# A change to a kernel

A Trainium2 kernel in Tile. Each change is traced through the code before it is run; then its result is given, and at the end why.

## The kernel

This version passes the check below.

~~~python
from contextlib import ExitStack
import concourse.bass as bass
import concourse.tile as tile
from concourse import mybir
from concourse.masks import make_identity
from concourse._compat import with_exitstack
F32 = mybir.dt.float32
AF = mybir.ActivationFunctionType
ALU = mybir.AluOpType
AX = mybir.AxisListType
PSUM = bass.MemoryType.PSUM
@with_exitstack
def kernel_body(
    ctx: ExitStack,
    tc: tile.TileContext,
    x: bass.AP,
    cond: bass.AP,
    context: bass.AP,
    ln_gamma: bass.AP,
    ln_beta: bass.AP,
    Wq: bass.AP,
    Wk: bass.AP,
    Wv: bass.AP,
    router_W: bass.AP,
    router_b: bass.AP,
    e_w1: bass.AP,
    e_b1: bass.AP,
    e_w2: bass.AP,
    e_b2: bass.AP,
    gate_w1: bass.AP,
    gate_b1: bass.AP,
    gate_w2: bass.AP,
    gate_b2: bass.AP,
    out_w: bass.AP,
    out_b: bass.AP,
    out: bass.AP,
):
    nc = tc.nc
    P = 128
    B, T, H = x.shape
    CT = context.shape[1]
    E, C3, RH = e_w1.shape
    KH = H // P
    NT = T // P
    RC = RH // P
    NE = E * RC
    NCH = NE + H // P
    G0 = E * RH
    R0 = G0 + H
    WC = R0 + E
    SC = CT + E
    LN_EPS = 1e-5
    SCALE = float(H) ** -0.5
    const = ctx.enter_context(tc.tile_pool(name="const", bufs=1))
    setup = ctx.enter_context(tc.tile_pool(name="setup", bufs=2))
    xpool = ctx.enter_context(tc.tile_pool(name="xpool", bufs=4))
    work = ctx.enter_context(tc.tile_pool(name="work", bufs=2))
    hpool = ctx.enter_context(tc.tile_pool(name="hpool", bufs=4))
    ps_h = ctx.enter_context(tc.tile_pool(name="ps_h", bufs=2, space=PSUM))
    ps_m = ctx.enter_context(tc.tile_pool(name="ps_m", bufs=2, space=PSUM))
    ps_o = ctx.enter_context(tc.tile_pool(name="ps_o", bufs=2, space=PSUM))
    def misc(name):
        return ps_m.tile([P, 512], F32, tag="m", name=name)
    x_sb = {}
    def load_x(b):
        x_sb[b] = xpool.tile([P, NT, H], F32, tag="x", name=f"x_{b}")
        nc.sync.dma_start(x_sb[b], x[b].rearrange("(t p) d -> p t d", p=P))
    def rows_of(w):
        return w.rearrange("(k p) n -> p k n", p=P)
    def weight(src, name, eng):
        t = const.tile([P, src.shape[0] // P, src.shape[1]], F32, tag=name, name=name)
        eng.dma_start(t, rows_of(src))
        return t
    ctx_sb = const.tile([P, B * CT // P, H], F32, tag="ctx_sb", name="ctx_sb")
    nc.sync.dma_start(ctx_sb, context.flatten_outer_dims().rearrange("(t p) d -> p t d", p=P))
    load_x(0)
    wv_sb = weight(Wv, "wv_sb", nc.scalar)
    wk_sb = weight(Wk, "wk_sb", nc.scalar)
    wq_sb = weight(Wq, "wq_sb", nc.scalar)
    NR = NE + 3 * KH + E * KH
    rows = const.tile([NR, P], F32, tag="rows", name="rows")
    r = 0
    for src, n in (
        (e_b1.rearrange("e (c p) -> (e c) p", p=P), NE),
        (gate_b1.rearrange("(c p) -> c p", p=P), KH),
        (ln_gamma.rearrange("(c p) -> c p", p=P), KH),
        (ln_beta.rearrange("(c p) -> c p", p=P), KH),
        (e_b2.rearrange("e (c p) -> (e c) p", p=P), E * KH),
    ):
        nc.sync.dma_start(rows[r : r + n, :], src)
        r += n
    cond_sb = const.tile([B, H], F32, tag="cond_sb", name="cond_sb")
    nc.sync.dma_start(cond_sb, cond)
    w1 = const.tile([P, 2 * KH, WC], F32, tag="w1", name="w1")
    for lo in (KH, 0):
        sl = slice(lo * P, (lo + KH) * P)
        for e in range(E):
            nc.gpsimd.dma_start(
                w1[:, lo : lo + KH, e * RH : (e + 1) * RH], rows_of(e_w1[e, sl, :])
            )
        nc.gpsimd.dma_start(w1[:, lo : lo + KH, G0:R0], rows_of(gate_w1[sl, :]))
        nc.gpsimd.dma_start(w1[:, lo : lo + KH, R0:WC], rows_of(router_W[sl, :]))
    anchor = slice(2 * H, 3 * H)
    rwc = const.tile([P, KH, E], F32, tag="rwc", name="rwc")
    nc.scalar.dma_start(rwc, rows_of(router_W[anchor, :]))
    def row_to_all(src, name):
        t = const.tile([P, src.shape[0]], F32, tag=name, name=name)
        nc.scalar.dma_start(t, src.partition_broadcast(P))
        return t
    rb_bc = row_to_all(router_b, "rb_bc")
    gb2_bc = row_to_all(gate_b2, "gb2_bc")
    ob_bc = row_to_all(out_b, "ob_bc")
    ow_sb = weight(out_w, "ow_sb", nc.scalar)
    gw2_sb = weight(gate_w2, "gw2_sb", nc.scalar)
    ident = const.tile([P, P], F32, tag="ident", name="ident")
    make_identity(nc, ident)
    eps_t = const.tile([P, 1], F32, tag="eps_t", name="eps_t")
    nc.vector.memset(eps_t, LN_EPS)
    cols = const.tile([P, NR], F32, tag="cols", name="cols")
    pt = misc("pt_rows")
    nc.tensor.transpose(pt[:, :NR], rows, ident[:NR, :NR])
    nc.vector.tensor_copy(cols, pt[:, :NR])
    b1_c = cols[:, :NCH]
    gamma_c = cols[:, NCH : NCH + KH]
    beta_c = cols[:, NCH + KH : NCH + 2 * KH]
    b2_c = cols[:, NCH + 2 * KH :]
    condT = const.tile([P, KH, B], F32, tag="condT", name="condT")
    pt = misc("pt_cond")
    for k in range(KH):
        nc.tensor.transpose(pt[:, k * B : (k + 1) * B], cond_sb[:, k * P : (k + 1) * P], ident[:B, :B])
    nc.vector.tensor_copy(condT.rearrange("p k b -> p (k b)"), pt[:, : KH * B])
    ctxT = const.tile([P, KH, B * CT], F32, tag="ctxT", name="ctxT")
    for k in range(KH):
        pt = misc(f"pt_ctx_{k}")
        for t in range(B * CT // P):
            nc.tensor.transpose(pt[:, t * P : (t + 1) * P], ctx_sb[:, t, k * P : (k + 1) * P], ident)
        nc.vector.tensor_copy(ctxT[:, k, :], pt)
    wqT = const.tile([P, KH, H], F32, tag="wqT", name="wqT")
    for k in range(KH):
        pt = misc(f"pt_wq_{k}")
        for i in range(KH):
            nc.tensor.transpose(pt[:, i * P : (i + 1) * P], wq_sb[:, i, k * P : (k + 1) * P], ident)
        nc.vector.tensor_copy(wqT[:, k, :], pt[:, :H])
    def project(w_sb, src, evacuate, name):
        for m in range(KH):
            ps = misc(f"ps_{name}_{m}")
            for k in range(KH):
                nc.tensor.matmul(
                    ps[:, : B * CT],
                    w_sb[:, k, m * P : (m + 1) * P],
                    src[:, k, :],
                    start=(k == 0),
                    stop=(k == KH - 1),
                )
            evacuate(m, ps[:, : B * CT])
    vT = const.tile([P, KH, B * CT], F32, tag="vT", name="vT")
    kT = const.tile([P, KH, B * CT], F32, tag="kT", name="kT")
    project(wv_sb, ctxT, lambda m, ps: nc.scalar.copy(vT[:, m, :], ps), "v")
    project(wk_sb, ctxT, lambda m, ps: nc.vector.tensor_copy(kT[:, m, :], ps), "k")
    mr = const.tile([P, KH, B, SC], F32, tag="mr", name="mr")
    def keep_m(m, ps):
        nc.vector.tensor_copy(mr[:, m, :, :CT], ps.rearrange("p (b c) -> p b c", c=CT))
        nc.gpsimd.tensor_copy(
            mr[:, m, :, CT:], w1[:, m, R0:WC].unsqueeze(1).to_broadcast([P, B, E])
        )
    project(wqT, kT, keep_m, "m")
    S = {}
    def normalize(b):
        xb = x_sb[b]
        st = work.tile([P, NT, nc.vector.BN_STATS_DIM], F32, tag="st", name=f"st_{b}")
        mv = work.tile([P, NT, nc.vector.BN_AGGR_DIM], F32, tag="mv", name=f"mv_{b}")
        for t in range(NT):
            nc.vector.bn_stats(st[:, t, :], xb[:, t, :])
            nc.vector.bn_aggr(mv[:, t, :], st[:, t, :])
        sd = work.tile([P, NT], F32, tag="sd", name=f"sd_{b}")
        nc.scalar.activation(sd, mv[:, :, 1], AF.Sqrt, bias=eps_t)
        rstd = work.tile([P, NT], F32, tag="rstd", name=f"rstd_{b}")
        nc.vector.reciprocal(rstd, sd)
        xn = work.tile([P, NT, H], F32, tag="xn", name=f"xn_{b}")
        for t in range(NT):
            nc.vector.tensor_scalar(
                xn[:, t, :], xb[:, t, :], mv[:, t, 0:1], rstd[:, t : t + 1], ALU.subtract, ALU.mult
            )
        S["xn", b] = xn
    def transpose_x(b):
        xn = S.pop(("xn", b))
        nxT = work.tile([P, KH, T], F32, tag="nxT", name=f"nxT_{b}")
        for k in range(KH):
            pt = misc(f"pt_x_{b}_{k}")
            for t in range(NT):
                nc.tensor.transpose(pt[:, t * P : (t + 1) * P], xn[:, t, k * P : (k + 1) * P], ident)
            nc.vector.tensor_scalar(
                nxT[:, k, :], pt, gamma_c[:, k : k + 1], beta_c[:, k : k + 1], ALU.mult, ALU.add
            )
        S["nxT", b] = nxT
    def scores(b):
        nxT = S["nxT", b]
        ps = misc(f"ps_s_{b}")[:, : NT * SC].rearrange("p (t c) -> p t c", c=SC)
        for t in range(NT):
            for k in range(KH):
                nc.tensor.matmul(
                    ps[:, t, :],
                    nxT[:, k, t * P : (t + 1) * P],
                    mr[:, k, b, :],
                    start=(k == 0),
                    stop=(k == KH - 1),
                )
        mx = work.tile([P, NT], F32, tag="mx", name=f"mx_{b}")
        nc.vector.tensor_reduce(mx, ps[:, :, :CT], AX.X, ALU.max)
        nmx = work.tile([P, NT], F32, tag="nmx", name=f"nmx_{b}")
        nc.vector.tensor_scalar_mul(nmx, mx, -SCALE)
        lg = work.tile([P, NT, E], F32, tag="lg", name=f"lg_{b}")
        nc.vector.tensor_tensor(
            lg, ps[:, :, CT:], rbias[:, b, :].unsqueeze(1).to_broadcast([P, NT, E]), ALU.add
        )
        w = work.tile([P, NT, CT], F32, tag="w", name=f"w_{b}")
        sm = work.tile([P, NT], F32, tag="sm", name=f"sm_{b}")
        for t in range(NT):
            nc.scalar.activation(
                w[:, t, :], ps[:, t, :CT], AF.Exp, bias=nmx[:, t : t + 1], scale=SCALE,
                accum_out=sm[:, t : t + 1],
            )
        rs = work.tile([P, NT], F32, tag="rs", name=f"rs_{b}")
        nc.vector.reciprocal(rs, sm)
        nc.vector.tensor_tensor(w, w, rs.unsqueeze(2).to_broadcast([P, NT, CT]), ALU.mult)
        S["w", b], S["lg", b] = w, lg
    def transpose_w(b):
        w = S.pop(("w", b))
        base = (b % 2) * CT
        wT = work.tile([P, T], F32, tag="wT", name=f"wT_{b}")
        pt = misc(f"pt_w_{b}")
        for j in range(NT // 2):
            nc.tensor.transpose(
                pt[:, j * P : (j + 1) * P], w[:, 2 * j : 2 * j + 2, :].rearrange("p t c -> p (t c)"), ident
            )
        for i in range(2):
            nc.vector.tensor_copy(
                wT[base : base + CT, :].rearrange("p (j i t) -> p i j t", i=2, t=P)[:, i],
                pt[i * CT : (i + 1) * CT, : NT // 2 * P].rearrange("p (j t) -> p j t", t=P),
            )
        S["wT", b] = wT
    def router(b):
        wT, vw, lg = S["wT", b], S["vw", b // 2], S.pop(("lg", b))
        base = (b % 2) * CT
        ps = misc(f"ps_r_{b}")[:, : NT * E].rearrange("p (t c) -> p t c", c=E)
        for t in range(NT):
            nc.tensor.matmul(
                ps[:, t, :],
                wT[base : base + CT, t * P : (t + 1) * P],
                vw[base : base + CT, R0:WC],
                start=True,
                stop=True,
            )
        nc.vector.tensor_tensor(lg, ps, lg, ALU.add)
        mx = work.tile([P, NT], F32, tag="rmx", name=f"rmx_{b}")
        nc.vector.tensor_reduce(mx, lg, AX.X, ALU.max)
        nc.vector.tensor_tensor(lg, lg, mx.unsqueeze(2).to_broadcast([P, NT, E]), ALU.subtract)
        ex = work.tile([P, NT, E], F32, tag="ex", name=f"ex_{b}")
        nc.scalar.activation(ex, lg, AF.Exp)
        sm = work.tile([P, NT], F32, tag="rsm", name=f"rsm_{b}")
        nc.vector.tensor_reduce(sm, ex, AX.X, ALU.add)
        rs = work.tile([P, NT], F32, tag="rrs", name=f"rrs_{b}")
        nc.vector.reciprocal(rs, sm)
        pr = work.tile([P, NT, E], F32, tag="pr", name=f"pr_{b}")
        nc.vector.tensor_tensor(pr, ex, rs.unsqueeze(2).to_broadcast([P, NT, E]), ALU.mult)
        S["pr", b] = pr
    def value_weights(j):
        vw = work.tile([P, WC], F32, tag="vw", name=f"vw_{j}")
        for n0 in range(0, WC, 512):
            n1 = min(n0 + 512, WC)
            ps = misc(f"ps_vw_{j}_{n0}")
            for k in range(KH):
                nc.tensor.matmul(
                    ps[:, : n1 - n0],
                    vT[:, k, j * 2 * CT : (j + 1) * 2 * CT],
                    w1[:, KH + k, n0:n1],
                    start=(k == 0),
                    stop=(k == KH - 1),
                )
            nc.vector.tensor_copy(vw[:, n0:n1], ps[:, : n1 - n0])
        S["vw", j] = vw
    abias = const.tile([P, NCH, B], F32, tag="abias", name="abias")
    rbias = const.tile([P, B, E], F32, tag="rbias", name="rbias")
    def anchor_router():
        ps = misc("ps_rb")
        for b in range(B):
            cb = setup.tile([P, KH, P], F32, tag="cb", name=f"cb_{b}")
            nc.gpsimd.tensor_copy(cb, condT[:, :, b : b + 1].to_broadcast([P, KH, P]))
            for k in range(KH):
                nc.tensor.matmul(
                    ps[:, b * E : (b + 1) * E], cb[:, k, :], rwc[:, k, :],
                    start=(k == 0), stop=(k == KH - 1),
                )
        nc.vector.tensor_tensor(
            rbias,
            ps[:, : B * E].rearrange("p (b e) -> p b e", e=E),
            rb_bc.unsqueeze(1).to_broadcast([P, B, E]),
            ALU.add,
        )
    def anchor_first_layer():
        ps = misc("ps_ab")
        for g in range(E + 1):
            src, n = (e_w1[g, anchor, :], RC) if g < E else (gate_w1[anchor, :], KH)
            wa = setup.tile([P, KH, RH], F32, tag="wa", name=f"wa_{g}")
            nc.gpsimd.dma_start(wa[:, :, : n * P], rows_of(src))
            for i in range(n):
                c = g * RC + i
                for k in range(KH):
                    nc.tensor.matmul(
                        ps[:, c * B : (c + 1) * B], wa[:, k, i * P : (i + 1) * P], condT[:, k, :],
                        start=(k == 0), stop=(k == KH - 1),
                    )
        nc.vector.tensor_tensor(
            abias,
            ps[:, : NCH * B].rearrange("p (c b) -> p c b", b=B),
            b1_c.unsqueeze(2).to_broadcast([P, NCH, B]),
            ALU.add,
        )
    w2o = const.tile([P, NE, H], F32, tag="w2o", name="w2o")
    b2o = const.tile([P, E, H], F32, tag="b2o", name="b2o")
    def second_layer(e):
        w2 = setup.tile([P, RC, H], F32, tag="w2", name=f"w2_{e}")
        nc.gpsimd.dma_start(w2, rows_of(e_w2[e]))
        for i in range(RC):
            c = e * RC + i
            pt = misc(f"pt_w2_{c}")
            for k in range(KH):
                nc.tensor.transpose(pt[:, k * P : (k + 1) * P], w2[:, i, k * P : (k + 1) * P], ident)
            w2T = setup.tile([P, KH, P], F32, tag="w2T", name=f"w2T_{c}")
            nc.vector.tensor_copy(w2T.rearrange("p k c -> p (k c)"), pt[:, : KH * P])
            ps = misc(f"ps_w2o_{c}")
            for k in range(KH):
                nc.tensor.matmul(
                    ps[:, :H], w2T[:, k, :], ow_sb[:, k, :], start=(k == 0), stop=(k == KH - 1)
                )
            nc.vector.tensor_copy(w2o[:, c, :], ps[:, :H])
        bb = setup.tile([P, KH, P], F32, tag="cb", name=f"bb_{e}")
        nc.gpsimd.tensor_copy(
            bb, b2_c[:, e * KH : (e + 1) * KH].unsqueeze(2).to_broadcast([P, KH, P])
        )
        ps = misc(f"ps_b2o_{e}")
        for k in range(KH):
            nc.tensor.matmul(ps[:, :H], bb[:, k, :], ow_sb[:, k, :], start=(k == 0), stop=(k == KH - 1))
        nc.vector.tensor_copy(b2o[:, e, :], ps[:, :H])
    def first_layer(b, c):
        nxT, wT, vw = S["nxT", b], S["wT", b], S["vw", b // 2]
        base = (b % 2) * CT
        sl = slice(c * P, (c + 1) * P)
        if c % RC == 0:
            g = c // RC
            S["h", b, g] = hpool.tile([P, RC, T], F32, tag="h", name=f"h_{b}_{g}")
        h = S["h", b, c // RC]
        ps = ps_h.tile([P, T], F32, tag="h", name=f"ps_h_{b}_{c}")
        for k in range(KH):
            nc.tensor.matmul(ps, w1[:, k, sl], nxT[:, k, :], start=(k == 0), stop=False)
        nc.tensor.matmul(
            ps, vw[base : base + CT, sl], wT[base : base + CT, :], start=False, stop=True
        )
        nc.scalar.activation(h[:, c % RC, :], ps, AF.Silu, bias=abias[:, c, b : b + 1])
    def outputs(b, t):
        pr = S["pr", b]
        ts = slice(t * P, (t + 1) * P)
        ps = ps_o.tile([P, E + 1, H], F32, tag="o", name=f"ps_o_{b}_{t}")
        for g in range(E + 1):
            n = RC if g < E else KH
            h = S["h", b, g]
            for i in range(n):
                rhs = w2o[:, g * RC + i, :] if g < E else gw2_sb[:, i, :]
                nc.tensor.matmul(ps[:, g, :], h[:, i, ts], rhs, start=(i == 0), stop=(i == n - 1))
        acc = work.tile([P, H], F32, tag="acc", name=f"acc_{b}_{t}")
        for e in range(E):
            nc.vector.scalar_tensor_tensor(
                acc, b2o[:, e, :], pr[:, t, e : e + 1], acc if e else ob_bc, ALU.mult, ALU.add
            )
        for e in range(E):
            nc.vector.scalar_tensor_tensor(
                acc, ps[:, e, :], pr[:, t, e : e + 1], acc, ALU.mult, ALU.add
            )
        gt = work.tile([P, H], F32, tag="gt", name=f"gt_{b}_{t}")
        nc.vector.tensor_tensor(gt, ps[:, E, :], gb2_bc, ALU.add)
        nc.scalar.activation(gt, gt, AF.Sigmoid)
        nc.vector.tensor_tensor(acc, acc, gt, ALU.mult)
        y = work.tile([P, H], F32, tag="y", name=f"y_{b}_{t}")
        nc.gpsimd.tensor_tensor(y, acc, x_sb[b][:, t, :], ALU.add)
        nc.sync.dma_start(out[b, ts, :], y)
    load_x(1)
    normalize(0)
    transpose_x(0)
    anchor_router()
    scores(0)
    value_weights(0)
    transpose_w(0)
    router(0)
    anchor_first_layer()
    load_x(2)
    for b in range(B):
        after = {}
        if b == 0:
            for e in range(E):
                after.setdefault(4 * e + 3, []).append((second_layer, e))
        if b + 1 < B:
            after.setdefault(0, []).append((normalize, b + 1))
            after.setdefault(2, []).append((transpose_x, b + 1))
            after.setdefault(5, []).append((scores, b + 1))
            if (b + 1) % 2 == 0:
                after.setdefault(7, []).append((value_weights, (b + 1) // 2))
            after.setdefault(9, []).append((transpose_w, b + 1))
            after.setdefault(12, []).append((router, b + 1))
        for c in range(NCH):
            first_layer(b, c)
            for step, arg in after.get(c, ()):
                step(arg)
        for t in range(NT):
            outputs(b, t)
        if b + 3 < B:
            load_x(b + 3)
_INS = ["x", "cond_1024", "ctx_1024"] + [
    "L0_xcond_" + n
    for n in (
        "ln_gamma", "ln_beta", "Wq", "Wk", "Wv", "router_W", "router_b", "e_w1", "e_b1", "e_w2",
        "e_b2", "gate_w1", "gate_b1", "gate_w2", "gate_b2", "out_w", "out_b",
    )
]
_OUTS = [((8, 512, 256), "float32")]
def kernel(**inputs):
    import numpy as _np
    import concourse.bacc as _bacc
    import concourse.tile as _tile
    from concourse import mybir as _mybir
    from concourse.bass_utils import run_bass_kernel_spmd as _run
    nc = _bacc.Bacc("TRN2", target_bir_lowering=False, num_devices=1)
    arrays, args = {}, []
    for name in _INS:
        a = _np.ascontiguousarray(inputs[name])
        arrays[f"in_{name}_dram"] = a
        args.append(nc.dram_tensor(f"in_{name}_dram", a.shape, _mybir.dt.from_np(a.dtype), kind="ExternalInput").ap())
    for i, (shape, dtype) in enumerate(_OUTS):
        dt = _mybir.dt.from_np(_np.dtype(dtype))
        args.append(nc.dram_tensor(f"out_{i}_dram", shape, dt, kind="ExternalOutput").ap())
    with _tile.TileContext(nc) as tc:
        kernel_body(tc, *args)
    r = _run(nc, [arrays], core_ids=[0])
    got = tuple(r.results[0][f"out_{i}_dram"] for i in range(len(_OUTS)))
    return got[0]
~~~

## The check

Each version is built for the chip and then run in the instruction-level simulator with its race detector on. The run must end, and the outputs must be finite and agree with the reference within bounds. A version can fail by a data race, a semaphore race, a deadlock, NaN or inf, wrong values, a read of memory that it has not written, or a refusal by the build. The simulator fills memory that was never written with NaN and refuses most reads of bytes that still belong to an earlier tile. Tile gives a tile its slot at its first write; tiles of one tag take their slots in the order in which the code first writes them, while other ready work may be reordered; a deadlock over slots is found when the kernel is built.

## Change 1, to the kernel above

~~~diff
--- before.py
+++ after.py
@@ -47,36 +47,47 @@
     NCH = NE + H // P
     G0 = E * RH
     R0 = G0 + H
-    WC = R0 + E
     SC = CT + E
+    NP = B // 2
     LN_EPS = 1e-5
     SCALE = float(H) ** -0.5
     const = ctx.enter_context(tc.tile_pool(name="const", bufs=1))
     setup = ctx.enter_context(tc.tile_pool(name="setup", bufs=2))
     xpool = ctx.enter_context(tc.tile_pool(name="xpool", bufs=4))
+    npool = ctx.enter_context(tc.tile_pool(name="npool", bufs=4))
     work = ctx.enter_context(tc.tile_pool(name="work", bufs=2))
-    hpool = ctx.enter_context(tc.tile_pool(name="hpool", bufs=4))
-    ps_h = ctx.enter_context(tc.tile_pool(name="ps_h", bufs=2, space=PSUM))
+    hpool = ctx.enter_context(tc.tile_pool(name="hpool", bufs=1))
+    ps_h = ctx.enter_context(tc.tile_pool(name="ps_h", bufs=6, space=PSUM))
     ps_m = ctx.enter_context(tc.tile_pool(name="ps_m", bufs=2, space=PSUM))
-    ps_o = ctx.enter_context(tc.tile_pool(name="ps_o", bufs=2, space=PSUM))
     def misc(name):
         return ps_m.tile([P, 512], F32, tag="m", name=name)
+    def bank(name):
+        return ps_h.tile([P, 512], F32, tag="h", name=name)
+    def h_tile(i, g, name):
+        return hpool.tile([P, RC if g < E else KH, T], F32, tag=f"h{i}{g}", name=name)
     x_sb = {}
     def load_x(b):
         x_sb[b] = xpool.tile([P, NT, H], F32, tag="x", name=f"x_{b}")
         nc.sync.dma_start(x_sb[b], x[b].rearrange("(t p) d -> p t d", p=P))
     def rows_of(w):
         return w.rearrange("(k p) n -> p k n", p=P)
-    def weight(src, name, eng):
-        t = const.tile([P, src.shape[0] // P, src.shape[1]], F32, tag=name, name=name)
-        eng.dma_start(t, rows_of(src))
+    def row_to_all(src, name):
+        t = const.tile([P, src.shape[0]], F32, tag=name, name=name)
+        nc.gpsimd.dma_start(t, src.partition_broadcast(P))
         return t
-    ctx_sb = const.tile([P, B * CT // P, H], F32, tag="ctx_sb", name="ctx_sb")
-    nc.sync.dma_start(ctx_sb, context.flatten_outer_dims().rearrange("(t p) d -> p t d", p=P))
-    load_x(0)
-    wv_sb = weight(Wv, "wv_sb", nc.scalar)
-    wk_sb = weight(Wk, "wk_sb", nc.scalar)
-    wq_sb = weight(Wq, "wq_sb", nc.scalar)
+    NX = B * CT // P
+    scr = h_tile(1, 2, "scr_ctx").rearrange("p r t -> p (r t)")
+    ctx_sb = scr[:, : NX * H].rearrange("p (t d) -> p t d", d=H)
+    ctxT = scr[:, NX * H : NX * H + KH * B * CT].rearrange("p (k c) -> p k c", c=B * CT)
+    scr = h_tile(1, 1, "scr_w").rearrange("p r t -> p (r t)")
+    wk_sb, wq_sb, wqT, wv_sb = (
+        scr[:, i * KH * H : (i + 1) * KH * H].rearrange("p (k n) -> p k n", n=H) for i in range(4)
+    )
+    scr = h_tile(0, 2, "scr_k").rearrange("p r t -> p (r t)")
+    kT = scr[:, : KH * B * CT].rearrange("p (k c) -> p k c", c=B * CT)
+    rwb = scr[:, KH * B * CT : KH * B * CT + KH * E * P].rearrange("p (k e q) -> p k e q", e=E, q=P)
+    scr = h_tile(0, 1, "scr_r").rearrange("p r t -> p (r t)")
+    rab = scr[:, : KH * E * P].rearrange("p (k e q) -> p k e q", e=E, q=P)
     NR = NE + 3 * KH + E * KH
     rows = const.tile([NR, P], F32, tag="rows", name="rows")
     r = 0
@@ -87,83 +98,155 @@
         (ln_beta.rearrange("(c p) -> c p", p=P), KH),
         (e_b2.rearrange("e (c p) -> (e c) p", p=P), E * KH),
     ):
-        nc.sync.dma_start(rows[r : r + n, :], src)
+        nc.gpsimd.dma_start(rows[r : r + n, :], src)
         r += n
     cond_sb = const.tile([B, H], F32, tag="cond_sb", name="cond_sb")
-    nc.sync.dma_start(cond_sb, cond)
-    w1 = const.tile([P, 2 * KH, WC], F32, tag="w1", name="w1")
-    for lo in (KH, 0):
-        sl = slice(lo * P, (lo + KH) * P)
-        for e in range(E):
-            nc.gpsimd.dma_start(
-                w1[:, lo : lo + KH, e * RH : (e + 1) * RH], rows_of(e_w1[e, sl, :])
-            )
-        nc.gpsimd.dma_start(w1[:, lo : lo + KH, G0:R0], rows_of(gate_w1[sl, :]))
-        nc.gpsimd.dma_start(w1[:, lo : lo + KH, R0:WC], rows_of(router_W[sl, :]))
+    nc.gpsimd.dma_start(cond_sb, cond)
     anchor = slice(2 * H, 3 * H)
-    rwc = const.tile([P, KH, E], F32, tag="rwc", name="rwc")
-    nc.scalar.dma_start(rwc, rows_of(router_W[anchor, :]))
-    def row_to_all(src, name):
-        t = const.tile([P, src.shape[0]], F32, tag=name, name=name)
-        nc.scalar.dma_start(t, src.partition_broadcast(P))
-        return t
+    rw = const.tile([P, 3 * KH, E], F32, tag="rw", name="rw")
+    nc.gpsimd.dma_start(rw, rows_of(router_W))
     rb_bc = row_to_all(router_b, "rb_bc")
+    nc.sync.dma_start(ctx_sb, context.flatten_outer_dims().rearrange("(t p) d -> p t d", p=P))
+    nc.scalar.dma_start(wk_sb, rows_of(Wk))
+    nc.scalar.dma_start(wq_sb, rows_of(Wq))
+    load_x(0)
+    load_x(1)
+    nc.scalar.dma_start(wv_sb, rows_of(Wv))
+    w1 = const.tile([P, 2 * KH, R0], F32, tag="w1", name="w1")
+    wa = {}
+    def load_first(g):
+        src, n = (e_w1[g], RH) if g < E else (gate_w1, H)
+        cs = slice(g * RH, g * RH + n)
+        nc.scalar.dma_start(w1[:, KH:, cs], rows_of(src[H : 2 * H, :]))
+        nc.sync.dma_start(w1[:, :KH, cs], rows_of(src[:H, :]))
+        wa[g] = setup.tile([P, KH, RH], F32, tag="wl", name=f"wa_{g}")
+        nc.scalar.dma_start(wa[g][:, :, :n], rows_of(src[anchor, :]))
+    load_first(0)
+    load_first(1)
     gb2_bc = row_to_all(gate_b2, "gb2_bc")
     ob_bc = row_to_all(out_b, "ob_bc")
-    ow_sb = weight(out_w, "ow_sb", nc.scalar)
-    gw2_sb = weight(gate_w2, "gw2_sb", nc.scalar)
     ident = const.tile([P, P], F32, tag="ident", name="ident")
     make_identity(nc, ident)
     eps_t = const.tile([P, 1], F32, tag="eps_t", name="eps_t")
     nc.vector.memset(eps_t, LN_EPS)
     cols = const.tile([P, NR], F32, tag="cols", name="cols")
-    pt = misc("pt_rows")
-    nc.tensor.transpose(pt[:, :NR], rows, ident[:NR, :NR])
-    nc.vector.tensor_copy(cols, pt[:, :NR])
     b1_c = cols[:, :NCH]
     gamma_c = cols[:, NCH : NCH + KH]
     beta_c = cols[:, NCH + KH : NCH + 2 * KH]
     b2_c = cols[:, NCH + 2 * KH :]
     condT = const.tile([P, KH, B], F32, tag="condT", name="condT")
-    pt = misc("pt_cond")
-    for k in range(KH):
-        nc.tensor.transpose(pt[:, k * B : (k + 1) * B], cond_sb[:, k * P : (k + 1) * P], ident[:B, :B])
-    nc.vector.tensor_copy(condT.rearrange("p k b -> p (k b)"), pt[:, : KH * B])
-    ctxT = const.tile([P, KH, B * CT], F32, tag="ctxT", name="ctxT")
-    for k in range(KH):
-        pt = misc(f"pt_ctx_{k}")
-        for t in range(B * CT // P):
-            nc.tensor.transpose(pt[:, t * P : (t + 1) * P], ctx_sb[:, t, k * P : (k + 1) * P], ident)
-        nc.vector.tensor_copy(ctxT[:, k, :], pt)
-    wqT = const.tile([P, KH, H], F32, tag="wqT", name="wqT")
-    for k in range(KH):
-        pt = misc(f"pt_wq_{k}")
-        for i in range(KH):
-            nc.tensor.transpose(pt[:, i * P : (i + 1) * P], wq_sb[:, i, k * P : (k + 1) * P], ident)
-        nc.vector.tensor_copy(wqT[:, k, :], pt[:, :H])
+    def small_transposes():
+        pt = bank("pt_rows")
+        nc.tensor.transpose(pt[:, :NR], rows, ident[:NR, :NR])
+        nc.vector.tensor_copy(cols, pt[:, :NR])
+        pt = bank("pt_cond")
+        for k in range(KH):
+            nc.tensor.transpose(
+                pt[:, k * B : (k + 1) * B], cond_sb[:, k * P : (k + 1) * P], ident[:B, :B]
+            )
+        nc.vector.tensor_copy(condT.rearrange("p k b -> p (k b)"), pt[:, : KH * B])
+    def context_transposes():
+        for k in range(KH):
+            pt = bank(f"pt_ctx_{k}")
+            for t in range(NX):
+                nc.tensor.transpose(
+                    pt[:, t * P : (t + 1) * P], ctx_sb[:, t, k * P : (k + 1) * P], ident
+                )
+            (nc.scalar.copy if k else nc.vector.tensor_copy)(ctxT[:, k, :], pt)
+    def wq_transposes():
+        pt = bank("pt_wq")
+        for k in range(KH):
+            for i in range(KH):
+                nc.tensor.transpose(
+                    pt[:, k * H + i * P : k * H + (i + 1) * P], wq_sb[:, i, k * P : (k + 1) * P], ident
+                )
+        nc.scalar.copy(wqT.rearrange("p k n -> p (k n)"), pt)
+    vT = const.tile([P, KH, B * CT], F32, tag="vT", name="vT")
+    mr = const.tile([P, KH, B, SC], F32, tag="mr", name="mr")
     def project(w_sb, src, evacuate, name):
         for m in range(KH):
-            ps = misc(f"ps_{name}_{m}")
+            ps = bank(f"ps_{name}_{m}")
             for k in range(KH):
                 nc.tensor.matmul(
-                    ps[:, : B * CT],
-                    w_sb[:, k, m * P : (m + 1) * P],
-                    src[:, k, :],
-                    start=(k == 0),
-                    stop=(k == KH - 1),
-                )
-            evacuate(m, ps[:, : B * CT])
-    vT = const.tile([P, KH, B * CT], F32, tag="vT", name="vT")
-    kT = const.tile([P, KH, B * CT], F32, tag="kT", name="kT")
-    project(wv_sb, ctxT, lambda m, ps: nc.scalar.copy(vT[:, m, :], ps), "v")
-    project(wk_sb, ctxT, lambda m, ps: nc.vector.tensor_copy(kT[:, m, :], ps), "k")
-    mr = const.tile([P, KH, B, SC], F32, tag="mr", name="mr")
+                    ps, w_sb[:, k, m * P : (m + 1) * P], src[:, k, :], start=(k == 0), stop=(k == KH - 1)
+                )
+            evacuate(m, ps)
     def keep_m(m, ps):
         nc.vector.tensor_copy(mr[:, m, :, :CT], ps.rearrange("p (b c) -> p b c", c=CT))
         nc.gpsimd.tensor_copy(
-            mr[:, m, :, CT:], w1[:, m, R0:WC].unsqueeze(1).to_broadcast([P, B, E])
+            mr[:, m, :, CT:], rw[:, m, :].unsqueeze(1).to_broadcast([P, B, E])
         )
-    project(wqT, kT, keep_m, "m")
+    rbias = const.tile([P, B, E], F32, tag="rbias", name="rbias")
+    vr = const.tile([P, B, E, CT], F32, tag="vr", name="vr")
+    def router_setup():
+        nc.gpsimd.tensor_copy(rab, rw[:, 2 * KH :, :].unsqueeze(3).to_broadcast([P, KH, E, P]))
+        nc.gpsimd.tensor_copy(rwb, rw[:, KH : 2 * KH, :].unsqueeze(3).to_broadcast([P, KH, E, P]))
+        ps = bank("ps_rb")
+        for e in range(E):
+            for k in range(KH):
+                nc.tensor.matmul(
+                    ps[:, e * B : (e + 1) * B], rab[:, k, e, :], condT[:, k, :],
+                    start=(k == 0), stop=(k == KH - 1),
+                )
+        for e in range(E):
+            nc.vector.tensor_scalar(
+                rbias[:, :, e], ps[:, e * B : (e + 1) * B], rb_bc[:, e : e + 1], None, ALU.add
+            )
+        for e in range(E):
+            ps = bank(f"ps_vr_{e}")
+            for k in range(KH):
+                nc.tensor.matmul(ps, rwb[:, k, e, :], vT[:, k, :], start=(k == 0), stop=(k == KH - 1))
+            nc.vector.tensor_copy(vr[:, :, e, :], ps.rearrange("p (b c) -> p b c", c=CT))
+    abias = const.tile([P, NCH, B], F32, tag="abias", name="abias")
+    def anchor_first_layer(g):
+        n = RC if g < E else KH
+        ps = misc(f"ps_ab_{g}")
+        for i in range(n):
+            for k in range(KH):
+                nc.tensor.matmul(
+                    ps[:, i * B : (i + 1) * B], wa[g][:, k, i * P : (i + 1) * P], condT[:, k, :],
+                    start=(k == 0), stop=(k == KH - 1),
+                )
+        cs = slice(g * RC, g * RC + n)
+        nc.vector.tensor_tensor(
+            abias[:, cs, :],
+            ps[:, : n * B].rearrange("p (c b) -> p c b", b=B),
+            b1_c[:, cs].unsqueeze(2).to_broadcast([P, n, B]),
+            ALU.add,
+        )
+    w2o = const.tile([P, NE, H], F32, tag="w2o", name="w2o")
+    b2o = const.tile([P, E, H], F32, tag="b2o", name="b2o")
+    w2 = {}
+    def load_second(e):
+        w2[e] = setup.tile([P, RC, H], F32, tag="wl", name=f"w2_{e}")
+        nc.sync.dma_start(w2[e], rows_of(e_w2[e]))
+    def second_layer(e):
+        w2T = setup.tile([P, KH, RH], F32, tag="w2T", name=f"w2T_{e}", bufs=1)
+        for k in range(KH):
+            pt = misc(f"pt_w2_{e}_{k}")
+            for i in range(RC):
+                nc.tensor.transpose(
+                    pt[:, i * P : (i + 1) * P], w2[e][:, i, k * P : (k + 1) * P], ident
+                )
+            nc.vector.tensor_copy(w2T[:, k, :], pt)
+        for i in range(0, RC, 2):
+            ps = misc(f"ps_w2o_{e}_{i}")
+            for d in range(2):
+                for k in range(KH):
+                    nc.tensor.matmul(
+                        ps[:, d * H : (d + 1) * H], w2T[:, k, (i + d) * P : (i + d + 1) * P], ow_sb[:, k, :],
+                        start=(k == 0), stop=(k == KH - 1),
+                    )
+            c = e * RC + i
+            nc.vector.tensor_copy(w2o[:, c : c + 2, :].rearrange("p c n -> p (c n)"), ps)
+        bb = setup.tile([P, KH, P], F32, tag="bb", name=f"bb_{e}", bufs=1)
+        nc.gpsimd.tensor_copy(
+            bb, b2_c[:, e * KH : (e + 1) * KH].unsqueeze(2).to_broadcast([P, KH, P])
+        )
+        ps = misc(f"ps_b2o_{e}")
+        for k in range(KH):
+            nc.tensor.matmul(ps[:, :H], bb[:, k, :], ow_sb[:, k, :], start=(k == 0), stop=(k == KH - 1))
+        nc.vector.tensor_copy(b2o[:, e, :], ps[:, :H])
     S = {}
     def normalize(b):
         xb = x_sb[b]
@@ -184,7 +267,7 @@
         S["xn", b] = xn
     def transpose_x(b):
         xn = S.pop(("xn", b))
-        nxT = work.tile([P, KH, T], F32, tag="nxT", name=f"nxT_{b}")
+        nxT = npool.tile([P, KH, T], F32, tag="nxT", name=f"nxT_{b}")
         for k in range(KH):
             pt = misc(f"pt_x_{b}_{k}")
             for t in range(NT):
@@ -194,7 +277,10 @@
             )
         S["nxT", b] = nxT
     def scores(b):
-        nxT = S["nxT", b]
+        nxT, j, i = S["nxT", b], b // 2, b % 2
+        if i == 0:
+            S["w", j] = work.tile([P, NT, 2, CT], F32, tag="w", name=f"w_{j}")
+        w = S["w", j][:, :, i, :]
         ps = misc(f"ps_s_{b}")[:, : NT * SC].rearrange("p (t c) -> p t c", c=SC)
         for t in range(NT):
             for k in range(KH):
@@ -213,7 +299,6 @@
         nc.vector.tensor_tensor(
             lg, ps[:, :, CT:], rbias[:, b, :].unsqueeze(1).to_broadcast([P, NT, E]), ALU.add
         )
-        w = work.tile([P, NT, CT], F32, tag="w", name=f"w_{b}")
         sm = work.tile([P, NT], F32, tag="sm", name=f"sm_{b}")
         for t in range(NT):
             nc.scalar.activation(
@@ -223,35 +308,30 @@
         rs = work.tile([P, NT], F32, tag="rs", name=f"rs_{b}")
         nc.vector.reciprocal(rs, sm)
         nc.vector.tensor_tensor(w, w, rs.unsqueeze(2).to_broadcast([P, NT, CT]), ALU.mult)
-        S["w", b], S["lg", b] = w, lg
-    def transpose_w(b):
-        w = S.pop(("w", b))
-        base = (b % 2) * CT
-        wT = work.tile([P, T], F32, tag="wT", name=f"wT_{b}")
-        pt = misc(f"pt_w_{b}")
-        for j in range(NT // 2):
+        S["lg", b] = lg
+    def transpose_w(j):
+        w = S["w", j]
+        wT = work.tile([P, T], F32, tag="wT", name=f"wT_{j}")
+        pt = misc(f"pt_w_{j}")
+        for t in range(NT):
             nc.tensor.transpose(
-                pt[:, j * P : (j + 1) * P], w[:, 2 * j : 2 * j + 2, :].rearrange("p t c -> p (t c)"), ident
-            )
-        for i in range(2):
-            nc.vector.tensor_copy(
-                wT[base : base + CT, :].rearrange("p (j i t) -> p i j t", i=2, t=P)[:, i],
-                pt[i * CT : (i + 1) * CT, : NT // 2 * P].rearrange("p (j t) -> p j t", t=P),
-            )
-        S["wT", b] = wT
+                pt[:, t * P : (t + 1) * P], w[:, t, :, :].rearrange("p i c -> p (i c)"), ident
+            )
+        nc.vector.tensor_copy(wT, pt)
+        S["wT", j] = wT
     def router(b):
-        wT, vw, lg = S["wT", b], S["vw", b // 2], S.pop(("lg", b))
-        base = (b % 2) * CT
-        ps = misc(f"ps_r_{b}")[:, : NT * E].rearrange("p (t c) -> p t c", c=E)
-        for t in range(NT):
-            nc.tensor.matmul(
-                ps[:, t, :],
-                wT[base : base + CT, t * P : (t + 1) * P],
-                vw[base : base + CT, R0:WC],
-                start=True,
-                stop=True,
-            )
-        nc.vector.tensor_tensor(lg, ps, lg, ALU.add)
+        j, i = b // 2, b % 2
+        w, lg = S["w", j][:, :, i, :], S.pop(("lg", b))
+        pv = work.tile([P, NT, E, CT], F32, tag="pv", name=f"pv_{b}", bufs=1)
+        nc.vector.tensor_tensor(
+            pv,
+            w.unsqueeze(2).to_broadcast([P, NT, E, CT]),
+            vr[:, b, :, :].unsqueeze(1).to_broadcast([P, NT, E, CT]),
+            ALU.mult,
+        )
+        le = work.tile([P, NT, E], F32, tag="le", name=f"le_{b}")
+        nc.vector.tensor_reduce(le, pv, AX.X, ALU.add)
+        nc.vector.tensor_tensor(lg, le, lg, ALU.add)
         mx = work.tile([P, NT], F32, tag="rmx", name=f"rmx_{b}")
         nc.vector.tensor_reduce(mx, lg, AX.X, ALU.max)
         nc.vector.tensor_tensor(lg, lg, mx.unsqueeze(2).to_broadcast([P, NT, E]), ALU.subtract)
@@ -261,112 +341,58 @@
         nc.vector.tensor_reduce(sm, ex, AX.X, ALU.add)
         rs = work.tile([P, NT], F32, tag="rrs", name=f"rrs_{b}")
         nc.vector.reciprocal(rs, sm)
-        pr = work.tile([P, NT, E], F32, tag="pr", name=f"pr_{b}")
+        pr = npool.tile([P, NT, E], F32, tag="pr", name=f"pr_{b}")
         nc.vector.tensor_tensor(pr, ex, rs.unsqueeze(2).to_broadcast([P, NT, E]), ALU.mult)
         S["pr", b] = pr
-    def value_weights(j):
-        vw = work.tile([P, WC], F32, tag="vw", name=f"vw_{j}")
-        for n0 in range(0, WC, 512):
-            n1 = min(n0 + 512, WC)
-            ps = misc(f"ps_vw_{j}_{n0}")
+    def value_weights(j, g):
+        if g == 0:
+            S["vw", j] = work.tile([P, R0], F32, tag="vw", name=f"vw_{j}")
+        vw = S["vw", j]
+        n0, n1 = g * RH, min((g + 1) * RH, R0)
+        ps = misc(f"ps_vw_{j}_{g}")
+        for k in range(KH):
+            nc.tensor.matmul(
+                ps[:, : n1 - n0],
+                vT[:, k, j * 2 * CT : (j + 1) * 2 * CT],
+                w1[:, KH + k, n0:n1],
+                start=(k == 0),
+                stop=(k == KH - 1),
+            )
+        nc.vector.tensor_copy(vw[:, n0:n1], ps[:, : n1 - n0])
+    def first_layer(j, c0):
+        wT, vw = S["wT", j], S["vw", j]
+        g = c0 // RC
+        if c0 % RC == 0:
+            for i in range(2):
+                S["h", i, g] = h_tile(i, g, f"h_{2 * j + i}_{g}")
+        cs = [(c, i) for c in (c0, c0 + 1) for i in range(2)]
+        ps = {(c, i): bank(f"ps_h_{2 * j + i}_{c}") for c, i in cs}
+        for c, i in cs:
+            half = slice(i * CT, (i + 1) * CT)
+            nc.tensor.matmul(
+                ps[c, i], vw[half, c * P : (c + 1) * P], wT[half, :], start=True, stop=False
+            )
+        for c, i in cs:
+            b = 2 * j + i
             for k in range(KH):
                 nc.tensor.matmul(
-                    ps[:, : n1 - n0],
-                    vT[:, k, j * 2 * CT : (j + 1) * 2 * CT],
-                    w1[:, KH + k, n0:n1],
-                    start=(k == 0),
-                    stop=(k == KH - 1),
-                )
-            nc.vector.tensor_copy(vw[:, n0:n1], ps[:, : n1 - n0])
-        S["vw", j] = vw
-    abias = const.tile([P, NCH, B], F32, tag="abias", name="abias")
-    rbias = const.tile([P, B, E], F32, tag="rbias", name="rbias")
-    def anchor_router():
-        ps = misc("ps_rb")
-        for b in range(B):
-            cb = setup.tile([P, KH, P], F32, tag="cb", name=f"cb_{b}")
-            nc.gpsimd.tensor_copy(cb, condT[:, :, b : b + 1].to_broadcast([P, KH, P]))
-            for k in range(KH):
-                nc.tensor.matmul(
-                    ps[:, b * E : (b + 1) * E], cb[:, k, :], rwc[:, k, :],
-                    start=(k == 0), stop=(k == KH - 1),
-                )
-        nc.vector.tensor_tensor(
-            rbias,
-            ps[:, : B * E].rearrange("p (b e) -> p b e", e=E),
-            rb_bc.unsqueeze(1).to_broadcast([P, B, E]),
-            ALU.add,
-        )
-    def anchor_first_layer():
-        ps = misc("ps_ab")
-        for g in range(E + 1):
-            src, n = (e_w1[g, anchor, :], RC) if g < E else (gate_w1[anchor, :], KH)
-            wa = setup.tile([P, KH, RH], F32, tag="wa", name=f"wa_{g}")
-            nc.gpsimd.dma_start(wa[:, :, : n * P], rows_of(src))
-            for i in range(n):
-                c = g * RC + i
-                for k in range(KH):
-                    nc.tensor.matmul(
-                        ps[:, c * B : (c + 1) * B], wa[:, k, i * P : (i + 1) * P], condT[:, k, :],
-                        start=(k == 0), stop=(k == KH - 1),
-                    )
-        nc.vector.tensor_tensor(
-            abias,
-            ps[:, : NCH * B].rearrange("p (c b) -> p c b", b=B),
-            b1_c.unsqueeze(2).to_broadcast([P, NCH, B]),
-            ALU.add,
-        )
-    w2o = const.tile([P, NE, H], F32, tag="w2o", name="w2o")
-    b2o = const.tile([P, E, H], F32, tag="b2o", name="b2o")
-    def second_layer(e):
-        w2 = setup.tile([P, RC, H], F32, tag="w2", name=f"w2_{e}")
-        nc.gpsimd.dma_start(w2, rows_of(e_w2[e]))
-        for i in range(RC):
-            c = e * RC + i
-            pt = misc(f"pt_w2_{c}")
-            for k in range(KH):
-                nc.tensor.transpose(pt[:, k * P : (k + 1) * P], w2[:, i, k * P : (k + 1) * P], ident)
-            w2T = setup.tile([P, KH, P], F32, tag="w2T", name=f"w2T_{c}")
-            nc.vector.tensor_copy(w2T.rearrange("p k c -> p (k c)"), pt[:, : KH * P])
-            ps = misc(f"ps_w2o_{c}")
-            for k in range(KH):
-                nc.tensor.matmul(
-                    ps[:, :H], w2T[:, k, :], ow_sb[:, k, :], start=(k == 0), stop=(k == KH - 1)
-                )
-            nc.vector.tensor_copy(w2o[:, c, :], ps[:, :H])
-        bb = setup.tile([P, KH, P], F32, tag="cb", name=f"bb_{e}")
-        nc.gpsimd.tensor_copy(
-            bb, b2_c[:, e * KH : (e + 1) * KH].unsqueeze(2).to_broadcast([P, KH, P])
-        )
-        ps = misc(f"ps_b2o_{e}")
-        for k in range(KH):
-            nc.tensor.matmul(ps[:, :H], bb[:, k, :], ow_sb[:, k, :], start=(k == 0), stop=(k == KH - 1))
-        nc.vector.tensor_copy(b2o[:, e, :], ps[:, :H])
-    def first_layer(b, c):
-        nxT, wT, vw = S["nxT", b], S["wT", b], S["vw", b // 2]
-        base = (b % 2) * CT
-        sl = slice(c * P, (c + 1) * P)
-        if c % RC == 0:
-            g = c // RC
-            S["h", b, g] = hpool.tile([P, RC, T], F32, tag="h", name=f"h_{b}_{g}")
-        h = S["h", b, c // RC]
-        ps = ps_h.tile([P, T], F32, tag="h", name=f"ps_h_{b}_{c}")
-        for k in range(KH):
-            nc.tensor.matmul(ps, w1[:, k, sl], nxT[:, k, :], start=(k == 0), stop=False)
-        nc.tensor.matmul(
-            ps, vw[base : base + CT, sl], wT[base : base + CT, :], start=False, stop=True
-        )
-        nc.scalar.activation(h[:, c % RC, :], ps, AF.Silu, bias=abias[:, c, b : b + 1])
+                    ps[c, i], w1[:, k, c * P : (c + 1) * P], S["nxT", b][:, k, :],
+                    start=False, stop=(k == KH - 1),
+                )
+            nc.scalar.activation(
+                S["h", i, g][:, c % RC, :], ps[c, i], AF.Silu, bias=abias[:, c, b : b + 1]
+            )
     def outputs(b, t):
-        pr = S["pr", b]
+        pr, i = S["pr", b], b % 2
         ts = slice(t * P, (t + 1) * P)
-        ps = ps_o.tile([P, E + 1, H], F32, tag="o", name=f"ps_o_{b}_{t}")
+        po = [bank(f"ps_o_{b}_{t}_{d}") for d in range(2)]
         for g in range(E + 1):
             n = RC if g < E else KH
-            h = S["h", b, g]
-            for i in range(n):
-                rhs = w2o[:, g * RC + i, :] if g < E else gw2_sb[:, i, :]
-                nc.tensor.matmul(ps[:, g, :], h[:, i, ts], rhs, start=(i == 0), stop=(i == n - 1))
+            h = S["h", i, g]
+            out_g = po[g // 2][:, g % 2 * H : (g % 2 + 1) * H]
+            for q in range(n):
+                rhs = w2o[:, g * RC + q, :] if g < E else gw2_sb[:, q, :]
+                nc.tensor.matmul(out_g, h[:, q, ts], rhs, start=(q == 0), stop=(q == n - 1))
         acc = work.tile([P, H], F32, tag="acc", name=f"acc_{b}_{t}")
         for e in range(E):
             nc.vector.scalar_tensor_tensor(
@@ -374,46 +400,74 @@
             )
         for e in range(E):
             nc.vector.scalar_tensor_tensor(
-                acc, ps[:, e, :], pr[:, t, e : e + 1], acc, ALU.mult, ALU.add
+                acc, po[e // 2][:, e % 2 * H : (e % 2 + 1) * H], pr[:, t, e : e + 1], acc,
+                ALU.mult, ALU.add,
             )
         gt = work.tile([P, H], F32, tag="gt", name=f"gt_{b}_{t}")
-        nc.vector.tensor_tensor(gt, ps[:, E, :], gb2_bc, ALU.add)
+        nc.vector.tensor_tensor(gt, po[1][:, H:], gb2_bc, ALU.add)
         nc.scalar.activation(gt, gt, AF.Sigmoid)
         nc.vector.tensor_tensor(acc, acc, gt, ALU.mult)
         y = work.tile([P, H], F32, tag="y", name=f"y_{b}_{t}")
         nc.gpsimd.tensor_tensor(y, acc, x_sb[b][:, t, :], ALU.add)
         nc.sync.dma_start(out[b, ts, :], y)
-    load_x(1)
-    normalize(0)
-    transpose_x(0)
-    anchor_router()
-    scores(0)
-    value_weights(0)
-    transpose_w(0)
-    router(0)
-    anchor_first_layer()
-    load_x(2)
-    for b in range(B):
-        after = {}
-        if b == 0:
-            for e in range(E):
-                after.setdefault(4 * e + 3, []).append((second_layer, e))
-        if b + 1 < B:
-            after.setdefault(0, []).append((normalize, b + 1))
-            after.setdefault(2, []).append((transpose_x, b + 1))
-            after.setdefault(5, []).append((scores, b + 1))
-            if (b + 1) % 2 == 0:
-                after.setdefault(7, []).append((value_weights, (b + 1) // 2))
-            after.setdefault(9, []).append((transpose_w, b + 1))
-            after.setdefault(12, []).append((router, b + 1))
-        for c in range(NCH):
-            first_layer(b, c)
-            for step, arg in after.get(c, ()):
-                step(arg)
-        for t in range(NT):
-            outputs(b, t)
-        if b + 3 < B:
-            load_x(b + 3)
+    ow_sb = const.tile([P, KH, H], F32, tag="ow_sb", name="ow_sb")
+    gw2_sb = const.tile([P, KH, H], F32, tag="gw2_sb", name="gw2_sb")
+    with tc.manual_schedule(engines={mybir.EngineType.PE}):
+        context_transposes()
+        wq_transposes()
+        project(wk_sb, ctxT, lambda m, ps: nc.scalar.copy(kT[:, m, :], ps), "k")
+        small_transposes()
+        normalize(0)
+        transpose_x(0)
+        project(wqT, kT, keep_m, "m")
+        normalize(1)
+        transpose_x(1)
+        scores(0)
+        scores(1)
+        project(wv_sb, ctxT, lambda m, ps: nc.scalar.copy(vT[:, m, :], ps), "v")
+        router_setup()
+        value_weights(0, 0)
+        transpose_w(0)
+        router(0)
+        router(1)
+        anchor_first_layer(0)
+        load_first(2)
+        load_first(3)
+        nc.sync.dma_start(ow_sb, rows_of(out_w))
+        nc.sync.dma_start(gw2_sb, rows_of(gate_w2))
+        for j in range(NP):
+            after = {}
+            def behind(n, *step):
+                after.setdefault(n, []).append(step)
+            if j == 0:
+                for n, g in enumerate((1, 2, 3)):
+                    behind(n, value_weights, 0, g)
+                    behind(n, anchor_first_layer, g)
+                for e in range(E):
+                    behind(e + 2, load_second, e)
+                    behind(e + 3, second_layer, e)
+            if j + 1 < NP:
+                b0 = 2 * j + 2
+                behind(0, load_x, b0)
+                behind(0, load_x, b0 + 1)
+                behind(1, normalize, b0)
+                behind(2, normalize, b0 + 1)
+                behind(2, transpose_x, b0)
+                behind(3, transpose_x, b0 + 1)
+                behind(4, scores, b0)
+                behind(4, scores, b0 + 1)
+                for g in range(E + 1):
+                    behind(5 + g // 2, value_weights, j + 1, g)
+                behind(6, transpose_w, j + 1)
+                behind(6, router, b0)
+                behind(6, router, b0 + 1)
+            for n in range(NCH // 2):
+                first_layer(j, 2 * n)
+                for step, *args in after.get(n, ()):
+                    step(*args)
+            for i in range(2):
+                for t in range(NT):
+                    outputs(2 * j + i, t)
 _INS = ["x", "cond_1024", "ctx_1024"] + [
     "L0_xcond_" + n
     for n in (
~~~

### Trace

1. Hunks in order.
- Constants and pools: `WC` removed, `NP = B // 2`; new `npool` (bufs 4); `hpool` bufs 1 with tags `h{i}{g}`; `ps_h` 6 banks, `ps_o` removed; `ctx_sb`, `ctxT`, `wk_sb`, `wq_sb`, `wqT`, `wv_sb`, `kT`, `rwb`, `rab` become views of four h-tag tiles.
- Setup: small loads move to gpsimd; `rw` holds all of `router_W`; `load_first(g)` fills `w1` and `wa[g]` (tag `wl`, bufs 2); setup work becomes functions; `router_setup` writes `rbias`, `vr`; `w2[e]` shares `wl`; `w2T`, `bb` bufs 1.
- `transpose_x`: `nxT` in `npool`.
- `scores`: `w` is half of a pair tile `[P, NT, 2, CT]`.
- `scores`: old `w` allocation removed.
- `transpose_w`, `router`: per-pair transpose; router logits on VectorE through `pv`, `le`.
- `pr` in `npool`; `value_weights(j, g)`; `first_layer(j, c0)` with four banks; `outputs` with two banks.
- Tail: `po` reads; new order under `tc.manual_schedule(engines={mybir.EngineType.PE})`.

2. Shapes. T=512, H=256, B=8, so KH=2, NT=4, NP=4. `ctxT[:, k, :]` copies a 512-wide `pt`, so B·CT=512, CT=64, NX=4. The old PSUM budget is 2+2+2·n ≤ 8 banks, so (E+1)·256·4 B ≤ 4 KiB and E ≤ 3. The old steps at c=12 and `4*e+3` must run inside NCH = E·RC+2; E=3, RC=4, RH=512, NCH=14, R0=1792 fits. New PSUM: 6+2 = 8 banks.

3. Does SBUF fit? Per partition, KiB.
- const: rows 0.5, cond_sb 1, rw 0.1, w1 28, gb2/ob 2, ident 0.5, cols 0.1, vT 4, mr 4.2, vr 6, abias 0.45, w2o 12, b2o 3, ow/gw2 4, small 0.3: about 66.
- setup: wl 2×4, w2T 4, bb 1: 13. xpool 16. npool 16.2.
- hpool: six tiles of 8, two of 4: 56.
- work: xn 8, w 4, wT 4, pv 3, vw 14, acc/gt/y 6, small under 2: 41.
Total about 208 KiB against about 208 usable, so bytes are needed.

4. Bytes, each tile rounded to 32.
- const: 512+1024+96+32+28672+2048+512+32+128+64+4096+4288+96+6144+448+12288+3072+4096 = 67648.
- setup 13312; xpool 16384; npool 16384+256 = 16640; hpool 57344.
- work: st 192 (taking 6 stats; the constant is not printed), mv 64, sd, rstd, mx, nmx, sm, rs, rmx, rsm, rrs 9×64 = 576, xn 8192, w 4096, lg/le/ex 384, wT 4096, pv 3072, vw 14336, acc/gt/y 6144: 41152.
Sum 212480. The Trainium skill, SBUF — State Buffer, gives about 208 KiB = 212992 after the 16 KiB scratch. It fits with 512 bytes left; any further reservation by the builder is not in the printed lines.

5. Scratch views. Each is 2048 floats. `scr_ctx`: 0..1024 and 1024..2048. `scr_w`: four of 512. `scr_k`: kT 1024, rwb 2·3·128 = 768. `rab` 768. All disjoint and in range. Is a scratch tile still needed when its tag is reclaimed? `h01`, `h11` are first written by the Silu of `first_layer(0, 4)`, `h02`, `h12` by `first_layer(0, 8)`. The last scratch readers are the v projection and `router_setup`, both before the loop in TensorE order. The release comes first.

6. Can tag `wl` deadlock? Write order: wa0, wa1, wa2, wa3, w2_0, w2_1, w2_2. wa2 needs `anchor_first_layer(0)`, which precedes it. wa3 needs `anchor_first_layer(1)`, issued after `first_layer(0, 0)`; wa3's DMA sits on the scalar queue and is written before the Silus of that call. If ScalarE kept code order, the wa3 issue would wait for the anchor-1 matmuls, which follow `first_layer(0, 0)` and `value_weights(0, 1)` on TensorE. Those need four of six `h` banks, freed by prologue copies and the `rbias` adds; `ps_vw_0_1` and `ps_ab_1` take `m` slots freed by VectorE copies and the `abias` add. None needs a Silu. The sync DMAs of `w1` are independent. No cycle, even in code order. w2_0 needs anchor 2 (n=1), loaded at n=2; w2_1 needs anchor 3 (n=2), loaded at n=3; w2_2 needs `second_layer(0)` (n=3), loaded at n=4.

7. Are `vw` and `abias` ready per group? Call n has c0=2n, g=c0//4: n=0,1→g0, 2,3→g1, 4,5→g2, 6→g3 (c 12, 13). For j=0, group g is written after n=g−1: g1 after 0, g2 after 1, g3 after 2, each before use. For j+1, g0,g1 after n=5, g2,g3 after n=6. g=3 gives n0=1536, n1=1792, matching `cs = slice(1536, 1792)`. `w2o` ends after n=5, before `outputs`.

8. Other slots. x: x2,x3 fill slots 3,4; x4 needs x0, last read in `outputs(0,·)`, earlier in code; x6,x7 alike. nxT, pr: four slots, two pairs live. vw, wT, w: two slots, pairs j and j+1; `vw_2` needs `first_layer(0,·)` done. lg: two live, freed by `router` at n=6. xn: `normalize(3)` takes the second slot while xn_2 waits for `transpose_x(2)`. `h` tiles of pair j+1 wait for `outputs` matmuls of pair j, earlier on TensorE. `S["h", i, g]` is overwritten only after both `outputs` loops are traced. `scores(0)` is traced before `router_setup` though, and it reads `rbias`; see step 10.

9. PSUM groups. In `first_layer` the i=0 and i=1 matmuls with `vw` use rows 0–63 and 64–127, into separate tiles, so those two row tiles do not share a bank. Each bank gets one `start=True`, then two accumulating matmuls. In `outputs`, `ps_w2o`, `ps_rb`, `ps_ab` the groups in a bank finish in turn; the Trainium skill, PSUM — Partial Sum Buffer, says a later first matmul clears bits, not data. Values: `pt_w` rows are (i c), columns tokens, pairing with `vw[half]`; `vr[b,e,c]` = Σ v·router_W[H:2H], equal to the old `vw[:, R0:WC]`; `pt_wq` layout k·H+i·P matches `wqT`. GpSimd operands are all SBUF.

10. Who writes `rbias` before its first read? The read is in `scores`: `lg, ps[:, :, CT:], rbias[:, b, :]...ALU.add`. The only writer is the `tensor_scalar` into `rbias[:, :, e]` in `router_setup`. The old order was `anchor_router()` then `scores(0)`. The new order is `scores(0)`, `scores(1)`, the v projection, `router_setup()`. Dependencies come from trace order, so the reads in `scores(0)` and `scores(1)` have no earlier writer, and the later write is ordered after them. `lg_0`, `lg_1` are built from bytes never written, on every schedule. They would flow through `router(0)` and `router(1)`, `pr`, `acc` into `out[0]`, `out[1]`.

11. Other moved reads. `cols` and `condT` are written in `small_transposes` before `transpose_x(0)`; `mr` before `scores(0)`; `vT` before `router_setup`; `vr` before `router(0)`; `ow_sb` before `second_layer`. These close.

12. Forecast. The unwritten read of `rbias` in `scores(0)` is certain and is the first fault in execution. A space refusal is possible only if more than 512 bytes are reserved beyond the sum. The read is expected to be reported as a read of unwritten memory; NaN in `lg` is the second possibility, and a build refusal of a tile read before any write is the third.

Verdict before the run: it reads memory that it has not written, or goes out of bounds (chance of passing: 2 in 100).

### Result

The version read memory that it had not written, or went out of bounds.

~~~text
RuntimeError: Attempt to read data for sbuf tensor rbias_127 (id: 27) accessed memory that's uninitialized
~~~

## Trying a fix

Step 10 found this fault: `rbias_127` in the message is the `rbias` tile that `scores(0)` reads before `router_setup` writes it. The repair must trace the bias before the scores; only that half moves, so the value projection keeps its place.

~~~diff
--- before.py
+++ after.py
@@ -179,7 +179,6 @@
     rbias = const.tile([P, B, E], F32, tag="rbias", name="rbias")
     vr = const.tile([P, B, E, CT], F32, tag="vr", name="vr")
-    def router_setup():
+    def router_bias():
         nc.gpsimd.tensor_copy(rab, rw[:, 2 * KH :, :].unsqueeze(3).to_broadcast([P, KH, E, P]))
-        nc.gpsimd.tensor_copy(rwb, rw[:, KH : 2 * KH, :].unsqueeze(3).to_broadcast([P, KH, E, P]))
         ps = bank("ps_rb")
         for e in range(E):
@@ -193,4 +192,6 @@
                 rbias[:, :, e], ps[:, e * B : (e + 1) * B], rb_bc[:, e : e + 1], None, ALU.add
             )
+    def router_setup():
+        nc.gpsimd.tensor_copy(rwb, rw[:, KH : 2 * KH, :].unsqueeze(3).to_broadcast([P, KH, E, P]))
         for e in range(E):
             ps = bank(f"ps_vr_{e}")
@@ -423,4 +424,5 @@
         normalize(1)
         transpose_x(1)
+        router_bias()
         scores(0)
         scores(1)
~~~

All E columns of `rbias` are now written before `scores(0)`. Their inputs `rab`, `condT` and `rb_bc` are written earlier in the trace, and `ps_rb` takes an `h` bank that earlier evacuations free. No tile or byte is added. The remaining risk is a later fault that the early stop hid, in the pair layout or slot reuse of the main loop; the recount finds none. Chance of passing: 88 in 100.

The patched version passed the check.

The run confirms that `rbias` is written before `scores(0)` reads it and that the early stop hid no later fault that the check finds; the patched version was not run on a chip. The patch cures the fault. TensorE takes the `ps_rb` matmuls ahead of the scores, and `vr` stays behind the v projection. Moving the v projection and the whole `router_setup()` before `scores(0)` would also order the read, but would undo the change's placing of that projection after the scores.

## Why change 1 failed

The rule comes from the code and the message: a read is ordered only behind writes traced before it, and the simulator refuses this read of bytes never written. Before the change, `anchor_router()` standing before `scores(0)` protected the read.

A chip would be harmed too (not run): `lg` for batches 0 and 1 would take leftover SBUF bytes as router bias, and these pass through `pr` into `out`.

The trace in hindsight. The forecast of change 1 was right, and step 10 decided it.

Step 4 has one false term: the "128" counted for `cols`. NR = 12+6+6 = 24 floats is 96 bytes, already a multiple of 32. So "67648" is 67616, "212480" is 212448, and "512 bytes left" (repeated in step 12) is about 400, the limit itself being only about 208 KiB.

Step 2 inferred E, RC and CT from the code, as the input shapes are left out; step 4 guessed 6 stats for `st`. The result does not print these values, but it settles the doubts of step 12: the build accepted both the space and the read before a write, and the refusal came before any NaN. The trace named no second fault, and the patched version's pass shows none.

To carry over. When calls are reordered, check for each tile that the call that writes it stands before the first call that reads those bytes. A function that writes several tiles must stand before the first reader of the bytes that it writes in each, or be split as here.
